# A change to a kernel

A Trainium2 kernel in raw Bass. Each change is traced through the code before it is run; then its result is given, and at the end why.

## The inputs

From the reference program:

~~~python
kernel_name = 'mk_gnn_ffn_d1_gnn_r8_29f4da'
_drawn_inputs = setup_inputs
def setup_inputs(seed: int=0):
    np.random.seed(seed)
    _w = jnp.asarray
    def _rec_inputs():
        import jax
        import jax.numpy as jnp
        _gk = jax.random.key(seed)
        x = -6.415e-05 + 1 * jax.random.normal(jax.random.fold_in(_gk, 1), (1250, 1024), jnp.float32)
        src = jax.random.randint(jax.random.fold_in(_gk, 2), (40000,), 0, 1250, jnp.int32)
        dst = jax.random.randint(jax.random.fold_in(_gk, 3), (40000,), 0, 1250, jnp.int32)
        _o = jnp.argsort(dst, stable=True)
        src = src[_o]
        dst = dst[_o]
        return (x, src, dst)
    x, src, dst = _rec_inputs()
    def _L0_gnn_setup():
        import jax, jax.numpy as jnp
        import numpy as np
        N_NODES = 1250
        N_EDGES = 20000
        DIM = 1024
        key = jax.random.key(seed)
        k1, k2, k3 = jax.random.split(key, 3)
        x = jax.random.normal(k1, (N_NODES, DIM), dtype=jnp.float32)
        edge_index = jax.random.randint(k2, (2, N_EDGES), 0, N_NODES, dtype=jnp.int64)
        W = jax.random.normal(k3, (DIM, DIM), dtype=jnp.float32) * (1.0 / np.sqrt(DIM))
        b = jnp.zeros((DIM,), dtype=jnp.float32)
        return {'x': x, 'edge_index': edge_index, 'W': W, 'b': b}
    _L0_gnn_all = _L0_gnn_setup()
    _L0_gnn_in = {k: v for k, v in _L0_gnn_all.items() if k in ('W', 'b')}
    del _L0_gnn_all
    def _L0_ffn_setup():
        import jax, jax.numpy as jnp
        import numpy as np
        B, N, DIM = (2, 256, 1024)
        HEADS, DIM_HEAD, EXPERTS = (8, 64, 8)
        SCALE = DIM_HEAD ** (-0.5)
        key = jax.random.key(seed)
        ks = jax.random.split(key, 6)
        dim_inner = HEADS * DIM_HEAD
        return {'x': jax.random.normal(ks[0], (B, N, DIM), jnp.float32), 'w_q': jax.random.normal(ks[1], (DIM, dim_inner), jnp.float32) * 0.02, 'w_k': jax.random.normal(ks[2], (DIM, dim_inner), jnp.float32) * 0.02, 'w_gate': jax.random.normal(ks[3], (DIM, HEADS * EXPERTS), jnp.float32) * 0.02, 'value_experts': jax.random.normal(ks[4], (EXPERTS, HEADS, DIM, DIM_HEAD), jnp.float32) * 0.02, 'output_experts': jax.random.normal(ks[5], (EXPERTS, HEADS, DIM_HEAD, DIM), jnp.float32) * 0.02}
    _L0_ffn_all = _L0_ffn_setup()
    _L0_ffn_in = {k: v for k, v in _L0_ffn_all.items() if k in ('w_q', 'w_k', 'w_gate', 'value_experts', 'output_experts')}
    del _L0_ffn_all
    return {'x': x, 'src': src, 'dst': dst, 'L0_gnn_W': _L0_gnn_in['W'], 'L0_gnn_b': _L0_gnn_in['b'], 'L0_ffn_w_q': _L0_ffn_in['w_q'], 'L0_ffn_w_k': _L0_ffn_in['w_k'], 'L0_ffn_w_gate': _L0_ffn_in['w_gate'], 'L0_ffn_value_experts': _L0_ffn_in['value_experts'], 'L0_ffn_output_experts': _L0_ffn_in['output_experts']}
def setup_inputs(seed=0):
    import zlib
    import numpy as np
    out = dict(_drawn_inputs(seed))
    spreads = {'L0_gnn_b': (0.0, 0.1)}
    factors = {'L0_ffn_w_q': 8.0,
     'L0_ffn_w_k': 8.0,
     'L0_ffn_w_gate': 4.557,
     'L0_ffn_value_experts': 4.481,
     'L0_ffn_output_experts': 4.522}
    for name, (base, spread) in spreads.items():
        noise = np.random.default_rng([zlib.crc32(name.encode()), seed]).standard_normal(out[name].shape)
        drawn = base * np.exp(spread * noise) if base else spread * noise
        out[name] = jnp.asarray(drawn.astype(out[name].dtype))
    for name, factor in factors.items():
        out[name] = (out[name] * factor).astype(out[name].dtype)
    return out
~~~

## The kernel

This version passes the check below. Parts that the changes do not touch are left out, as marked.

~~~python
from contextlib import ExitStack
import concourse.bass as bass
from concourse import mybir
F32 = mybir.dt.float32
F32R = mybir.dt.float32r
BF16 = mybir.dt.bfloat16
FP16 = mybir.dt.float16
I32 = mybir.dt.int32
U16 = mybir.dt.uint16
ALU = mybir.AluOpType
ACT = mybir.ActivationFunctionType
AX_X = mybir.AxisListType.X
P = 128
N = 1250
D = 1024
E = 40000
HEADS, DH, EXPERTS = 8, 64, 8
# ... lines 18 to 23 stand in the diff
SCALE = DH ** -0.5
LN_EPS = 1e-5
# ... lines 26 to 28 left out
GROUPS = -(-E // GROUP)
FULL_GROUPS = E // GROUP
REST = E - FULL_GROUPS * GROUP
BLOCK = 32
BLOCKS = NP // BLOCK
KEYS = BLOCK * TILES
BLOCK_KEY = 1024
# ... lines 36 to 54 stand in the diff
    for stage in stages:
        first[stage] = n
        for k, slot in enumerate(SLOTS[stage[0]]):
            before[stage, k] = held.get(slot, -1)
# ... lines 59 to 61 left out
CHUNK_FIRST, CHUNK_BEFORE = plan_chunks()
PER_PAIR = sum(len(SLOTS[s]) for s in EACH)
def chunk_number(stage, p, k):
    if isinstance(p, int):
        return CHUNK_FIRST[stage, p] + k
    return (CHUNK_FIRST[stage, 1] - PER_PAIR + k) + p * PER_PAIR
def chunk_raw(stage, p, k):
    if isinstance(p, int):
        n = CHUNK_FIRST[stage, p] + k
        return n % RAW, n // RAW + 1
    n = CHUNK_FIRST[stage, 1] + k
    return n % RAW, p * (PER_PAIR // RAW) + (n // RAW + 1 - PER_PAIR // RAW)
def chunk_before(stage, p, k):
# ... lines 75 to 84 stand in the diff
    if not isinstance(value, int) or value > 0:
        engine.wait_ge(semaphore, value)
def build(nc, x, src, dst, gnn_w, gnn_b, w_q, w_k, w_gate, value_experts, output_experts, out):
    with ExitStack() as ctx:
        def sem(name):
            return ctx.enter_context(nc.semaphore(name))
# ... lines 91 to 98 left out
        class Region:
            def __init__(self, start):
                self.next = start
            def put(self, name, shape, dtype):
                t = at(name, self.next, shape, dtype)
                size = mybir.dt.size(dtype)
                for s in shape[1:]:
                    size *= s
                self.next += -(-size // 32) * 32
                return t
# ... lines 109 to 114 left out
        raw = r.put("raw", [P, RAW, HALF], F32)
        ident = r.put("ident", [P, P], F32)
# ... lines 117 to 123 stand in the diff
        stats = r.put("stats", [P, 2, 6], F32)
        dinv = r.put("dinv", [P, TILES], F32)
# ... lines 126 to 175 left out
        r = Region(z)
        q_st = [r.put(f"q_st{s}", [P, NP], F32R) for s in range(2)]
        kh_st = [r.put(f"kh_st{s}", [P, NP], F32R) for s in range(2)]
        kl_st = [r.put(f"kl_st{s}", [P, NP], F32R) for s in range(2)]
# ... lines 180 to 186 stand in the diff
        picked = r.put("picked", [P, 2, HALF], F32)
        prob = r.put("prob", [P, 2, NP], F32)
# ... lines 189 to 200 stand in the diff
        logitT = r.put("logitT", [HEADS * EXPERTS, NP], F32)
        g_all = r.put("g_all", [P, TILES * HEADS, EXPERTS], F32)
# ... lines 203 to 205 left out
        bank = ctx.enter_context(nc.psum_tensor("bank", [P, 8, HALF], F32))
# ... lines 207 to 221 left out
        chunk_used = sem("chunk_used")
# ... lines 223 to 234 left out
        held = sem("held")
# ... lines 236 to 251 left out
        x1_out = [sem(f"x1_out{i}") for i in range(2)]
# ... lines 253 to 257 left out
        values_pe = sem("values_pe")
        picked_done = sem("picked_done")
        value_done = sem("value_done")
# ... lines 261 to 267 stand in the diff
        exp_done = sem("exp_done")
        inv_done = sem("inv_done")
        norm_done = sem("norm_done")
        prob_done = sem("prob_done")
        pT_pe = sem("pT_pe")
# ... lines 273 to 281 stand in the diff
        acc_in = [sem(f"acc_in{i}") for i in range(2)]
        acc_done = sem("acc_done")
        block = ctx.enter_context(nc.Block())
        def cols(t, width=P):
            return slice(t * width, (t + 1) * width)
        def load_chunks(eng, stage, p, begin=0, end=KT):
            for k in range(begin, min(end, len(SLOTS[stage]))):
# ... lines 289 to 301 left out
                elif stage in ("O0", "O1"):
                    pair = p - 1
                    of = output_experts[k, bass.ds(2 * pair, 2), :, cols(int(stage[1]), HALF)].rearrange("h c n -> (h c) n")
                else:
                    w = (w_q, w_k)[k // 2]
                    to = to.rearrange("p (k c) -> p k c", k=4)
                    of = w.rearrange("(k p) c -> p k c", p=P)[:, 4 * (k % 2):4 * (k % 2) + 4, bass.ds(P * p, P)]
                eng.dma_start(to, of).then_inc(raw_in[slot], 16)
        def wait_dense(eng, done, stage, p, n, t):
            if t < TILES - 1:
# ... lines 312 to 329 stand in the diff
                    pe.matmul(acc_ap, w_lo, m_hi_ap, start=False, stop=stop)]
        @block.sync
        def _(sp):
            sp.wait_ge(filled, 3)
            for to, of in ((e_dst, dst), (e_dst_hi, dst), (e_src, src)):
                sp.dma_start(to[0:FULL_GROUPS, :], of[0:FULL_GROUPS * GROUP].rearrange("(g q) -> g q", q=GROUP)).then_inc(edges_in, 16)
                sp.dma_start(to[FULL_GROUPS:GROUPS, 0:REST], of[FULL_GROUPS * GROUP:E].rearrange("(g q) -> g q", g=1)).then_inc(edges_in, 16)
# ... lines 337 to 373 left out
            for i in range(2):
                sp.wait_ge(x1_out[i], 16 * TILES // 2)
            sp.wait_ge(agg_pe, TILES)
            for t in range(TILES):
                if t >= 3:
                    sp.wait_ge(xT_pe, TILES + t - 2)
# ... lines 380 to 390 stand in the diff
            def moe_out(p, m, to):
                t, n = m % TILES, m // TILES
                rows = LAST if t == TILES - 1 else P
# ... lines 394 to 411 stand in the diff
            load_chunks(sp, "VB", 0)
# ... lines 413 to 421 stand in the diff
        @block.gpsimd
        def _(pool):
# ... lines 424 to 426 left out
            pool.iota(key_offset[:, :], [[-BLOCK_KEY, BLOCKS]], **exact).then_inc(consts, 1)
# ... lines 428 to 442 left out
            pool.affine_select(out=before_tri[:, :], in_=before_tri[:, :], compare_op=ALU.is_gt, fill=0.0, base=0,
                               pattern=[[1, BLOCKS]], channel_multiplier=-1).then_inc(consts, 1)
            def hold(i):
# ... lines 446 to 452 stand in the diff
            for b in range(BLOCKS):
# ... lines 454 to 456 left out
                with pool.Fori(0, count) as i:
                    g = (first + i).with_bounds(min_val=0, max_val=GROUPS - 1)
                    pool.wait_ge(src_ready, OH_SLOTS * (past + i) + 1)
                    pool.tensor_copy(srel[:, :], modT[:, bass.ds(g, 1), :].rearrange("p a s -> p (a s)")).then_inc(srel_ready, 1)
                    for slot in range(OH_SLOTS):
                        pool.wait_ge(srel_ready, past + i + 1)
                        pool.wait_ge(onehot_used, OH_SLOTS * (past + i) + slot + 1)
                        hold(slot)
                        for s in range(POOL_SUBS):
                            last = pool.tensor_scalar(onehot[:, slot, s, 0:P], iota[:, 0:P],
# ... lines 467 to 483 stand in the diff
        @block.scalar
        def _(act):
# ... lines 486 to 536 left out
            def exps(g, i, w):
                n = 10 * g + i
                act.wait_ge(neg_done, n + 1)
                wait(act, pT_pe, 15 * g + (i // 2) * (i // 2 + 1) // 2)
# ... lines 541 to 543 left out
            def pT_hi_parts(g, s, q):
# ... lines 545 to 601 stand in the diff
                pe.wait_ge(ln_done, n + 1)
                if n >= 2:
                    pe.wait_ge(xT_lo_done, n - 1)
                b = 2 * (n % 2)
# ... lines 606 to 613 stand in the diff
                                 ring_hi[:, place, :], ring_lo[:, place, :], k == 0, k == KT - 1)[-1]
                    if t == TILES - 1:
# ... lines 616 to 621 stand in the diff
                for s in range(SUB):
                    last = pe.transpose(bank[:, 4 + n, cols(s, GROUPS)], of[:, cols(s)], ident[0:GROUPS, 0:GROUPS])
                last.then_inc(table_pe, 1)
# ... lines 625 to 680 left out
            GE = HEADS * EXPERTS
# ... lines 682 to 689 left out
            for t in range(TILES):
                last = pe.transpose(bank[:, 5 + t // 8, cols(t % 8, GE)], logitT[:, cols(t)], ident[0:GE, 0:GE])
                if t == 0:
                    last.then_inc(chunk_used, 1)
            last.then_inc(gate_pe, 1)
            pe.wait_ge(gate_step, 5)
            for t in range(TILES):
# ... lines 697 to 712 stand in the diff
                    to = bank[:, 2 + c // HALF, 0:e - c]
                    lhs = q_st[s][:, cols(i)]
                    pe.matmul(to, lhs, kh_st[s][:, c:e], start=True, stop=False)
                    last = pe.matmul(to, lhs, kl_st[s][:, c:e], start=False, stop=True)
                    if e == w:
                        edge = bank[:, 2 + c // HALF, e - c - 2 * P:e - c]
# ... lines 719 to 765 stand in the diff
                        place = SLOTS["QK"][2 * m + j]
# ... lines 767 to 772 stand in the diff
                                             k == 0, k == KT - 1)[-1]
                        last.then_inc(chunk_used, 1)
            def moe(p):
                for n in range(2):
                    stage = f"O{n}"
                    for t in range(TILES):
                        m = 20 * p + TILES * n + t
# ... lines 780 to 786 stand in the diff
                            if e % 4 == 0:
                                pe.wait_ge(m_lo_done, G + 1)
                            of_three = three(pe, bank[:, t % 2, :], m_hi[:, u, e % 4, :], m_lo[:, u, e % 4, :],
                                             ring_hi[:, place, :], ring_lo[:, place, :], e == 0, e == EXPERTS - 1)
                            last = of_three[-1]
                            if t == TILES - 1 and e == 4:
                                of_three[0].then_inc(chunk_used, 1)
                            if e % 4 == 3:
                                last.then_inc(m_used, 1)
                            elif t == TILES - 1:
                                last.then_inc(chunk_used, 1)
                        if t == TILES - 1:
                            pe.drain().then_inc(chunk_used, 1)
            values_and_attention(0, "VA", 0, None, None)
            qk(0)
# ... lines 802 to 814 stand in the diff
            dve.memset(e_dst[:, :], -(1 << 20)).then_inc(filled, 1)
# ... lines 816 to 983 left out
            chain(dve.tensor_tensor(top_v, g_t[:, :, :], g_m[:, :].unsqueeze(2).broadcast_to(flat), ALU.is_equal), gate_step)
            split_lo(dve, "VA", 0)
# ... lines 986 to 992 stand in the diff
                dve.tensor_tensor(mul, bank[:, t % 2, :].rearrange("p (e c) -> p e c", e=EXPERTS), hot,
                                  ALU.mult).then_inc(picked_done, 1)
                dve.wait_ge(picked_done, n + 1)
                wait(dve, v_step, 3 * g)
                dve.tensor_reduce(v_raw[:, t, :], mul.rearrange("p e c -> p c e"), AX_X, ALU.add).then_inc(value_done, 1)
            def finish_values(g, s):
                dve.wait_ge(value_done, 10 * g + 10)
                if s == 0:
                    wait(dve, pv_pe, 15 * g)
                mine = slice(s * DH, (s + 1) * DH)
                gates = gate[:, :, bass.ds(g, 1)].broadcast_to([P, TILES, DH])
                dve.tensor_tensor(v_raw[:, :, :], v_raw[:, :, :], gates, ALU.mult).then_inc(v_step, 1)
                dve.wait_ge(v_step, 3 * g + 1)
                dve.tensor_copy(v_hi[:, :, mine], v_raw[:, :, :]).then_inc(v_step, 1)
                dve.wait_ge(v_step, 3 * g + 2)
                dve.tensor_tensor(v_lo[:, :, mine], v_raw[:, :, :], v_hi[:, :, mine], ALU.subtract).then_inc(v_step, 1)
            def row_max(g, i, w):
                n = 10 * g + i
                dve.wait_ge(sim_pe, n + 1)
                wait(dve, norm_done, n - 1)
                dve.tensor_reduce(rowstat[:, 2, i % 2:i % 2 + 1],
                                  bank[:, 2:5, :].rearrange("p b c -> p (b c)")[:, 0:w], AX_X, ALU.max).then_inc(max_done, 1)
                dve.wait_ge(max_done, n + 1)
                wait(dve, exp_done, n - 1)
                dve.tensor_scalar(rowstat[:, 0, i % 2:i % 2 + 1], rowstat[:, 2, i % 2:i % 2 + 1], -SCALE, None,
                                  ALU.mult).then_inc(neg_done, 1)
            def row_norm(g, i, w):
                n = 10 * g + i
                one = slice(i % 2, i % 2 + 1)
                dve.wait_ge(exp_done, n + 1)
                dve.wait_ge(neg_done, n + 1)
                dve.reciprocal(rowstat[:, 2, one], rowstat[:, 1, one]).then_inc(inv_done, 1)
                dve.wait_ge(inv_done, n + 1)
                wait(dve, prob_done, n - 1)
                dve.tensor_tensor(rowstat[:, 3, one], rowstat[:, 2, one], gate[:, i, bass.ds(g, 1)],
                                  ALU.mult).then_inc(norm_done, 1)
# ... lines 1029 to 1082 stand in the diff
                    rows = LAST if t == TILES - 1 else P
                    dve.wait_ge(m_used, 2 * M + 2)
                    dve.wait_ge(acc_in[t % 2], 16 * ((p - 1) * 10 + m // 2 + 1))
                    dve.tensor_tensor(acc[0:rows, t % 2, :], acc[0:rows, t % 2, :], bank[0:rows, t % 2, :],
# ... lines 1087 to 1121 stand in the diff
def kernel(**inputs):
    import numpy as _np
# ... lines 1124 to 1136 left out
~~~

## The check

Each version is built for the chip and then run in the instruction-level simulator with its race detector on. The run must end, and the outputs must be finite and agree with the reference within bounds. A version can fail by a data race, a semaphore race, a deadlock, NaN or inf, wrong values, a read of memory that it has not written, or a refusal by the build. The simulator fills memory that was never written with NaN and refuses most reads of bytes that still belong to an earlier tile.

## Change 1, to the kernel above

~~~diff
--- before.py
+++ after.py
@@ -18,6 +18,7 @@
 PAIRS = HEADS // 2
 TILES = -(-N // P)
 NP = TILES * P
+QUADS = TILES // 2
 LAST = N - (TILES - 1) * P
 KT = D // P
 HALF = 512
@@ -36,19 +37,20 @@
 OH_SLOTS = 2
 PART = SUB // OH_SLOTS
 POOL_SUBS = 1
+M_SLOTS = 3
 RING, RAW = 10, 4
 SLOTS = {
     "W0": [0, 1, 2, 3, 4, 5, 6, 7],
     "W1": [8, 9, 0, 1, 2, 3, 4, 5],
     "G": [6],
-    "VA": [0, 1, 2, 3, 4, 5, 6, 7],
-    "O0": [8, 9, 0, 1, 2, 3, 4, 5],
-    "O1": [6, 7, 8, 9, 0, 1, 2, 3],
-    "QK": [4, 5, 6, 7],
-    "VB": [8, 9, 2, 3, 4, 5, 6, 7],
+    "VA": [4, 5, 0, 1, 2, 3, 6, 7],
+    "QK": [8, 9, 4, 5],
+    "O0": [0, 1, 2, 3, 6, 7, 8, 9],
+    "O1": [4, 5, 0, 1, 2, 3, 6, 7],
+    "VB": [8, 9, 0, 1, 2, 3, 6, 7],
 }
 FIRST = [("W0", 0), ("W1", 0), ("G", 0), ("VA", 0), ("QK", 0), ("VB", 0)]
-EACH = ["VA", "O0", "O1", "QK", "VB"]
+EACH = ["VA", "QK", "O0", "O1", "VB"]
 def plan_chunks():
     stages = FIRST + [(s, p) for p in range(1, PAIRS) for s in EACH] + [("O0", PAIRS), ("O1", PAIRS)]
     first, before, held, n = {}, {}, {}, 0
@@ -75,10 +77,7 @@
     if isinstance(p, int):
         return CHUNK_BEFORE[(stage, p), k] + 1
     gap = CHUNK_FIRST[stage, 1] + k - CHUNK_BEFORE[(stage, 1), k]
-    for q in range(2, PAIRS):
-        assert gap == CHUNK_FIRST[stage, q] + k - CHUNK_BEFORE[(stage, q), k] or stage == "VA"
-    if stage == "VA":
-        gap = min(CHUNK_FIRST[stage, q] + k - CHUNK_BEFORE[(stage, q), k] for q in range(1, PAIRS))
+    gap = min(CHUNK_FIRST[stage, q] + k - CHUNK_BEFORE[(stage, q), k] for q in range(1, PAIRS))
     return chunk_number(stage, p, k) - gap + 1
 assert PER_PAIR % RAW == 0
 def wait(engine, semaphore, value):
@@ -117,7 +116,7 @@
         ident_b = r.put("ident_b", [P, P], BF16)
         causal = r.put("causal", [P, 2, 2 * P], BF16)
         rank = r.put("rank", [P, EXPERTS], F32)
-        ones = r.put("ones", [P, P], F32)
+        ones = r.put("ones", [P, BLOCKS], F32)
         mv = r.put("mv", [P, TILES, 2], F32)
         rstd = r.put("rstd", [P, TILES], F32)
         nt = r.put("nt", [P, 4, TILES], F32)
@@ -180,7 +179,8 @@
         v_hi = r.put("v_hi", [P, TILES, P], F32R)
         v_lo = r.put("v_lo", [P, TILES, P], F32R)
         v_raw = r.put("v_raw", [P, TILES, DH], F32)
-        oT = r.put("oT", [P, NP], F32)
+        oT_hi = r.put("oT_hi", [P, NP], F32R)
+        oT_lo = r.put("oT_lo", [P, NP], F32R)
         top = r.put("top", [P, TILES, HEADS * EXPERTS], F32)
         gate = r.put("gate", [P, TILES, HEADS], F32)
         shared_at = r.next
@@ -189,12 +189,12 @@
         pT_hi = r.put("pT_hi", [P, 2, HALF], F32R)
         pT_lo = r.put("pT_lo", [P, 2, HALF], F32R)
         r = Region(shared_at)
-        masked = r.put("masked", [P, 4, P], F32)
-        m_hi = r.put("m_hi", [P, 4, 4, P], F32R)
-        m_lo = r.put("m_lo", [P, 4, 4, P], F32R)
+        m_hi = r.put("m_hi", [P, M_SLOTS, 4, P], F32R)
+        m_lo = r.put("m_lo", [P, M_SLOTS, 4, P], F32R)
         mask = r.put("mask", [P, 2, EXPERTS, P], BF16)
+        q_lo_at = r.next
         acc = r.put("acc", [P, 2, HALF], F32)
-        r = Region(shared_at)
+        r = Region(q_lo_at)
         q_lo = r.put("q_lo", [P, NP], F32R)
         r = Region(z)
         x2in = r.put("x2in", [P, 3, D], F32)
@@ -261,7 +261,8 @@
         v_step = sem("v_step")
         qk_hi = sem("qk_hi")
         qk_lo = sem("qk_lo")
-        qk_in = sem("qk_in")
+        q_in = sem("q_in")
+        k_in = sem("k_in")
         sim_pe = sem("sim_pe")
         max_done = sem("max_done")
         neg_done = sem("neg_done")
@@ -273,9 +274,9 @@
         pT_hi_done = sem("pT_hi_done")
         pT_lo_done = sem("pT_lo_done")
         pv_pe = sem("pv_pe")
+        o_hi = sem("o_hi")
         o_done = sem("o_done")
         mask_in = [sem(f"mask_in{i}") for i in range(2)]
-        masked_done = sem("masked_done")
         m_hi_done = sem("m_hi_done")
         m_lo_done = sem("m_lo_done")
         m_used = sem("m_used")
@@ -312,18 +313,24 @@
                 eng.wait_ge(done, (TILES - 1) * n + t + 1)
             else:
                 eng.wait_ge(chunk_used, chunk_number(stage, p, KT - 1) + 1)
-        def split_hi(act, stage, p):
-            for k, place in enumerate(SLOTS[stage]):
+        def split_hi(act, stage, p, begin=0, end=KT):
+            for k, place in list(enumerate(SLOTS[stage]))[begin:end]:
                 slot, times = chunk_raw(stage, p, k)
                 wait(act, raw_in[slot], times * 16)
                 wait(act, chunk_used, chunk_before(stage, p, k))
                 act.activation(ring_hi[:, place, :], raw[:, slot, :], ACT.Copy).then_inc(chunk_hi, 1)
-        def split_lo(dve, stage, p):
-            for k, place in enumerate(SLOTS[stage]):
+        def split_lo(dve, stage, p, begin=0, end=KT):
+            for k, place in list(enumerate(SLOTS[stage]))[begin:end]:
                 slot, times = chunk_raw(stage, p, k)
                 wait(dve, chunk_hi, chunk_number(stage, p, k) + 1)
                 dve.tensor_tensor(ring_lo[:, place, :], raw[:, slot, :], ring_hi[:, place, :],
                                   ALU.subtract).then_inc(chunk_lo, 1)
+        def due(g, s, i):
+            if i % 2 == 0 and i >= 2:
+                return g, s, i // 2 - 1
+            if i == 0 and s == 1:
+                return g - 1, 0, QUADS - 1
+            return None
         def three(pe, acc_ap, w_hi, w_lo, m_hi_ap, m_lo_ap, start, stop):
             return [pe.matmul(acc_ap, w_hi, m_hi_ap, start=start, stop=False),
                     pe.matmul(acc_ap, w_hi, m_lo_ap, start=False, stop=False),
@@ -380,11 +387,13 @@
                 sp.dma_start(x2in[:, t % 3, :], x1_dram[cols(t), :]).then_inc(x2_in[t % 3], 16)
             def moe_in(p, m):
                 t, n = m % TILES, m // TILES
-                sp.wait_ge(masked_done, (20 * p + m - 1) * 2)
+                sp.wait_ge(m_lo_done, (20 * p + m - 1) * 2)
                 for s in range(2):
                     rows = topT_dram[bass.ds((2 * (p - 1) + s) * EXPERTS, EXPERTS), cols(t)]
                     sp.dma_start(mask[s * DH:(s + 1) * DH, t % 2, :, :],
                                  rows.unsqueeze(0).broadcast_to([DH, EXPERTS, P])).then_inc(mask_in[t % 2], 16)
+                if m == 0 and not isinstance(p, int):
+                    sp.wait_ge(q_in, 32 * p + 32)
                 sp.wait_ge(x1_out[t % 2], (5 + (p - 1) * 10 + m // 2) * 16)
                 rows = LAST if t == TILES - 1 else P
                 sp.dma_start(acc[0:rows, t % 2, :], x1_dram[t * P:t * P + rows, cols(n, HALF)]).then_inc(acc_in[t % 2], 16)
@@ -394,18 +403,22 @@
                 sp.wait_ge(acc_done, 20 * p + m + 1)
                 sp.dma_start(to[t * P:t * P + rows, cols(n, HALF)], acc[0:rows, t % 2, :]).then_inc(x1_out[t % 2], 16)
             def moe(p, to):
-                load_chunks(sp, "O0", p, 0, RAW)
+                last = isinstance(p, int)
+                load_chunks(sp, "O0", p)
+                load_chunks(sp, "O1", p, 0, RAW)
                 sp.wait_ge(pv_pe, (2 * p) * 15)
-                if not (isinstance(p, int) and p == PAIRS):
+                if not last:
                     sp.wait_ge(v_step, (2 * p + 1) * 3)
                 moe_in(p, 0)
-                load_chunks(sp, "O0", p, RAW)
-                load_chunks(sp, "O1", p, 0, RAW)
                 for m in range(2 * TILES):
                     if m < 2 * TILES - 1:
                         moe_in(p, m + 1)
                     if m == TILES - 1:
                         load_chunks(sp, "O1", p, RAW)
+                    if not last and m == TILES:
+                        load_chunks(sp, "VB", p, 0, RAW)
+                    if not last and m == 2 * TILES - 1:
+                        load_chunks(sp, "VB", p, RAW)
                     moe_out(p, m, to)
             load_chunks(sp, "VA", 0)
             load_chunks(sp, "QK", 0)
@@ -413,9 +426,8 @@
             sp.wait_ge(topT_out, 16)
             with sp.Fori(1, PAIRS) as p:
                 load_chunks(sp, "VA", p)
+                load_chunks(sp, "QK", p)
                 moe(p, x1_dram)
-                load_chunks(sp, "QK", p)
-                load_chunks(sp, "VB", p)
             moe(PAIRS, out)
             for i in range(2):
                 sp.wait_ge(x1_out[i], (5 + PAIRS * 10) * 16)
@@ -446,7 +458,7 @@
                 return pool.tensor_tensor(scratch[:, i:i + 1], ident[:, 0:1], ident[:, 0:1], ALU.add)
             pool.wait_ge(consts, 14)
             for i, (semaphore, start) in enumerate((
-                    (masked_done, 40), (m_hi_done, 40), (m_lo_done, 40), (m_used, 40),
+                    (m_hi_done, 40), (m_lo_done, 40), (m_used, 40),
                     (acc_done, 20))):
                 pool.memset(scratch[:, 3 + i:4 + i], 0.0).then_inc(semaphore, start)
             pool.wait_ge(table_in, 16)
@@ -467,17 +479,19 @@
                                                       srel[:, PART * slot + s:PART * slot + s + 1], None, ALU.is_equal)
                         last.then_inc(src_ready, 1)
             def stack_halves(p):
-                pool.wait_ge(qk_lo, 4 * p + 4)
-                if not isinstance(p, int):
-                    pool.wait_ge(held, p)
-                hold(OH_SLOTS).then_inc(held, 1)
                 low, high = slice(0, DH), slice(DH, P)
-                for to, of in (
-                    (q_st[0][high, :], q_lo[low, :]), (kh_st[0][high, :], kh_st[0][low, :]),
-                    (kl_st[0][high, :], kl_st[0][low, :]), (q_st[1][low, :], q_lo[high, :]),
-                    (kh_st[1][low, :], kh_st[1][high, :]), (kl_st[1][low, :], kl_st[1][high, :]),
-                ):
-                    pool.dma_start(to, of).then_inc(qk_in, 16)
+                for m, copies in enumerate((
+                    ((q_st[0][high, :], q_lo[low, :]), (q_st[1][low, :], q_lo[high, :])),
+                    ((kh_st[0][high, :], kh_st[0][low, :]), (kl_st[0][high, :], kl_st[0][low, :]),
+                     (kh_st[1][low, :], kh_st[1][high, :]), (kl_st[1][low, :], kl_st[1][high, :])))):
+                    pool.wait_ge(qk_lo, 4 * p + 2 * m + 2)
+                    if not isinstance(p, int):
+                        pool.wait_ge(held, 2 * p + m)
+                    elif m == 1:
+                        pool.wait_ge(held, 1)
+                    hold(OH_SLOTS).then_inc(held, 1)
+                    for to, of in copies:
+                        pool.dma_start(to, of).then_inc((q_in, k_in)[m], 16)
             stack_halves(0)
             with pool.Fori(1, PAIRS) as p:
                 stack_halves(p)
@@ -545,57 +559,64 @@
                 for j in range(q + 1):
                     n = 15 * g + q * (q + 1) // 2 + j
                     b = (15 * s + q * (q + 1) // 2 + j) % 2
+                    if s == 0 and q == 0:
+                        for i in range(2):
+                            act.wait_ge(x1_out[i], (5 * g + 5) * 16)
                     act.wait_ge(pT_pe, n + 1)
                     wait(act, pv_pe, n - 1)
                     act.activation(pT_hi[:, b, :], bank[:, 5 + b, :], ACT.Copy).then_inc(pT_hi_done, 1)
+            def o_hi_part(g, s, q):
                 act.wait_ge(pv_pe, 15 * g + (q + 1) * (q + 2) // 2)
+                if s == 0 and q == 0:
+                    act.wait_ge(m_lo_done, 20 * g + 40)
                 part = slice(s * DH, (s + 1) * DH)
                 side = (s + q) % 2
-                act.activation(oT[part, cols(q, 2 * P)], bank[part, 7, cols(side, 2 * P)], ACT.Copy).then_inc(o_done, 1)
-            def attention(g, s):
-                if s == 0:
-                    act.wait_ge(masked_done, 20 * g + 40)
-                    act.wait_ge(m_used, 20 * g + 40)
-                    act.wait_ge(qk_in, 48 * g + 96)
+                act.activation(oT_hi[part, cols(q, 2 * P)], bank[part, 7, cols(side, 2 * P)], ACT.Copy).then_inc(o_hi, 1)
+            def attention(g, s, beside=None):
                 for i in range(TILES):
+                    ready = due(g, s, i)
+                    if ready:
+                        pT_hi_parts(*ready)
+                    if i == 0 and s == 0:
+                        act.wait_ge(m_used, 20 * g + 40)
+                        act.wait_ge(acc_done, 10 * g + 20)
                     exps(g, i, (i // 2 + 1) * 2 * P)
-                    if i % 2:
-                        pT_hi_parts(g, s, i // 2)
-            def qk_hi_parts(p):
-                for m in range(2):
-                    act.wait_ge(chunk_used, chunk_number("QK", p, 2 * m + 1) + 1)
-                    b = 2 + 3 * m
-                    for s in range(2):
-                        part = slice(s * DH, (s + 1) * DH)
-                        to = (q_st, kh_st)[m][s]
-                        act.activation(to[part, :], bank[part, b:b + 3, :].rearrange("p b c -> p (b c)")[:, 0:NP],
-                                       ACT.Copy).then_inc(qk_hi, 1)
-            def pair(p):
-                if not isinstance(p, int):
-                    attention(2 * p - 1, 1)
-                    split_hi(act, "O0", p)
-                    moe_hi_half(p, 0)
-                    split_hi(act, "O1", p)
-                    moe_hi_half(p, 1)
-                split_hi(act, "QK", p)
-                qk_hi_parts(p)
+                    if ready:
+                        o_hi_part(*ready)
+                    if i == TILES - 2 and beside:
+                        split_hi(act, *beside, 0, 2)
+                if beside:
+                    split_hi(act, *beside, 2)
+            def qk_hi_parts(p, m):
+                act.wait_ge(chunk_used, chunk_number("QK", p, 2 * m + 1) + 1)
+                b = 2 + 3 * m
+                for s in range(2):
+                    part = slice(s * DH, (s + 1) * DH)
+                    to = (q_st, kh_st)[m][s]
+                    act.activation(to[part, :], bank[part, b:b + 3, :].rearrange("p b c -> p (b c)")[:, 0:NP],
+                                   ACT.Copy).then_inc(qk_hi, 1)
+            split_hi(act, "QK", 0)
+            qk_hi_parts(0, 0)
+            qk_hi_parts(0, 1)
+            split_hi(act, "VB", 0)
+            attention(0, 0)
+            with act.Fori(1, PAIRS) as p:
+                split_hi(act, "VA", p)
+                attention(2 * p - 1, 1, ("QK", p))
+                pT_hi_parts(2 * p - 1, 1, QUADS - 1)
+                o_hi_part(2 * p - 1, 1, QUADS - 1)
+                split_hi(act, "O0", p, 0, 6)
+                qk_hi_parts(p, 0)
+                split_hi(act, "O0", p, 6)
+                qk_hi_parts(p, 1)
+                split_hi(act, "O1", p)
                 split_hi(act, "VB", p)
                 attention(2 * p, 0)
-            def moe_hi_half(p, half):
-                for n in range(20 * half, 20 * half + 20):
-                    G = 40 * p + n
-                    act.wait_ge(masked_done, G + 1)
-                    act.wait_ge(m_used, G - 3)
-                    act.activation(m_hi[:, n % 4, :, :], masked[:, :, :], ACT.Copy).then_inc(m_hi_done, 1)
-            pair(0)
-            with act.Fori(1, PAIRS) as p:
-                split_hi(act, "VA", p)
-                pair(p)
             attention(2 * PAIRS - 1, 1)
+            pT_hi_parts(2 * PAIRS - 1, 1, QUADS - 1)
+            o_hi_part(2 * PAIRS - 1, 1, QUADS - 1)
             split_hi(act, "O0", PAIRS)
-            moe_hi_half(PAIRS, 0)
             split_hi(act, "O1", PAIRS)
-            moe_hi_half(PAIRS, 1)
         @block.tensor
         def _(pe):
             def transposes(n, tiles_in):
@@ -606,8 +627,9 @@
                 for k in range(KT):
                     last = pe.transpose(bank[:, b + k // 4, cols(k % 4)], tiles_in[:, (n % TILES) % 3, cols(k)], ident[:, :])
                 last.then_inc(xT_pe, 1)
-            def dense(stage, p, t, acc_ap, done):
+            def dense(stage, p, t, acc_ap, done, ready=None):
                 for k, place in enumerate(SLOTS[stage]):
+                    attend_step(ready, k)
                     if t == 0:
                         pe.wait_ge(chunk_lo, chunk_number(stage, p, k) + 1)
                     last = three(pe, acc_ap, xT_hi[:, k, cols(t)], xT_lo[:, k, cols(t)],
@@ -616,6 +638,38 @@
                         last.then_inc(chunk_used, 1)
                 if t < TILES - 1:
                     last.then_inc(done, 1)
+            def attend_step(ready, k):
+                if ready is None:
+                    return
+                g, s, q = ready
+                if k <= q:
+                    n = 15 * g + q * (q + 1) // 2 + k
+                    b = (15 * s + q * (q + 1) // 2 + k) % 2
+                    if k == 0:
+                        pe.wait_ge(prob_done, 10 * g + 2 * q + 2)
+                if 2 <= k <= q + 2:
+                    side = (s + q) % 2
+                    rows = slice(0, DH) if s == 0 else slice(0, P)
+                    o = bank[rows, 7, cols(side, 2 * P)]
+                    j = k - 2
+                    nj = 15 * g + q * (q + 1) // 2 + j
+                    bj = (15 * s + q * (q + 1) // 2 + j) % 2
+                    if j == 0:
+                        pe.wait_ge(v_step, 3 * g + 3)
+                        wait(pe, o_done, 5 * g + q - 1)
+                    pe.wait_ge(pT_lo_done, nj + 1)
+                    for jj in range(2):
+                        u = 2 * j + jj
+                        last = three(pe, o, v_hi[:, u, rows], v_lo[:, u, rows], pT_hi[:, bj, cols(jj, 2 * P)],
+                                     pT_lo[:, bj, cols(jj, 2 * P)], u == 0, u == 2 * q + 1)[-1]
+                    last.then_inc(pv_pe, 1)
+                if k <= q:
+                    wait(pe, pT_lo_done, n - 1)
+                    for jj in range(2):
+                        for i in range(2):
+                            last = pe.transpose(bank[:, 5 + b, (2 * jj + i) * P:(2 * jj + i + 1) * P],
+                                                prob[:, i, cols(2 * k + jj)], ident[:, :])
+                    last.then_inc(pT_pe, 1)
             pe.wait_ge(consts, 14)
             pe.wait_ge(table_ready, 1)
             for n, of in enumerate((f_key, f_src)):
@@ -697,16 +751,16 @@
                 last = pe.transpose(bank[0:GE, 2 + t // 4, cols(t % 4)], top[:, t, :], ident[:, :])
             last.then_inc(gate_pe, 1)
             pe.wait_ge(gate_act, 3)
-            def values_tile(g, stage, p, t):
+            def values_tile(g, stage, p, t, ready):
                 n = 10 * g + t
                 wait(pe, picked_done, n - 1)
-                dense(stage, p, t, bank[:, t % 2, :], values_pe)
+                dense(stage, p, t, bank[:, t % 2, :], values_pe, ready)
             def sim_row(g, s, i):
                 n = 10 * g + i
                 w = (i // 2 + 1) * 2 * P
-                if i == 0:
-                    if s == 0:
-                        pe.wait_ge(qk_in, 48 * g + 96)
+                if i == 0 and s == 0:
+                    pe.wait_ge(q_in, 16 * g + 32)
+                    pe.wait_ge(k_in, 32 * g + 64)
                 wait(pe, exp_done, n)
                 for c in range(0, w, HALF):
                     e = min(w, c + HALF)
@@ -719,47 +773,17 @@
                         last = pe.matmul(edge, ident_b[:, :], causal[:, i % 2, :], start=False, stop=True,
                                          skip_group_check=True)
                 last.then_inc(sim_pe, 1)
-            def attend(g, s, q):
-                pe.wait_ge(prob_done, 10 * g + 2 * q + 2)
-                side = (s + q) % 2
-                rows = slice(0, DH) if s == 0 else slice(0, P)
-                o = bank[rows, 7, cols(side, 2 * P)]
-                def products(j):
-                    n = 15 * g + q * (q + 1) // 2 + j
-                    b = (15 * s + q * (q + 1) // 2 + j) % 2
-                    pe.wait_ge(pT_lo_done, n + 1)
-                    for jj in range(2):
-                        u = 2 * j + jj
-                        last = three(pe, o, v_hi[:, u, rows], v_lo[:, u, rows], pT_hi[:, b, cols(jj, 2 * P)],
-                                     pT_lo[:, b, cols(jj, 2 * P)], u == 0, u == 2 * q + 1)[-1]
-                    last.then_inc(pv_pe, 1)
-                for j in range(q + 1):
-                    n = 15 * g + q * (q + 1) // 2 + j
-                    b = (15 * s + q * (q + 1) // 2 + j) % 2
-                    wait(pe, pT_lo_done, n - 1)
-                    for jj in range(2):
-                        for i in range(2):
-                            last = pe.transpose(bank[:, 5 + b, (2 * jj + i) * P:(2 * jj + i + 1) * P],
-                                                prob[:, i, cols(2 * j + jj)], ident[:, :])
-                    last.then_inc(pT_pe, 1)
-                    if j == 0:
-                        pe.wait_ge(v_step, 3 * g + 3)
-                        wait(pe, o_done, 5 * g + q - 1)
-                    else:
-                        products(j - 1)
-                products(q)
             def values_and_attention(gv, stage, p, ga, sa):
                 for t in range(TILES):
                     if ga is not None:
                         sim_row(ga, sa, t)
-                    values_tile(gv, stage, p, t)
-                    if ga is not None and t % 2:
-                        attend(ga, sa, t // 2)
-            def qk(p):
+                    values_tile(gv, stage, p, t, due(ga, sa, t) if ga is not None else None)
+            def qk(p, ready=None):
                 for m in range(2):
                     b = 2 + 3 * m
                     if m == 0:
                         wait(pe, exp_done, 20 * p)
+                    else:
                         wait(pe, pT_lo_done, 30 * p)
                         wait(pe, o_done, 10 * p)
                     for j in range(2):
@@ -767,6 +791,8 @@
                         pe.wait_ge(chunk_lo, chunk_number("QK", p, 2 * m + j) + 1)
                         for kk in range(4):
                             k = 4 * j + kk
+                            if m == 0:
+                                attend_step(ready, k)
                             for c, w in ((0, HALF), (HALF, HALF), (2 * HALF, NP - 2 * HALF)):
                                 last = three(pe, bank[:, b + c // HALF, 0:w], ring_hi[:, place, cols(kk)],
                                              ring_lo[:, place, cols(kk)], xT_hi[:, k, c:c + w], xT_lo[:, k, c:c + w],
@@ -780,7 +806,7 @@
                         pe.wait_ge(acc_done, m - 1)
                         for e in range(EXPERTS):
                             G = 2 * m + e // 4
-                            u = (2 * (TILES * n + t) + e // 4) % 4
+                            u = (2 * (TILES * n + t) + e // 4) % M_SLOTS
                             place = SLOTS[stage][e]
                             if t == 0:
                                 pe.wait_ge(chunk_lo, chunk_number(stage, p, e) + 1)
@@ -802,13 +828,15 @@
             values_and_attention(1, "VB", 0, 0, 0)
             with pe.Fori(1, PAIRS) as p:
                 values_and_attention(2 * p, "VA", p, 2 * p - 1, 1)
+                qk(p, (2 * p - 1, 1, QUADS - 1))
                 moe(p)
-                qk(p)
                 values_and_attention(2 * p + 1, "VB", p, 2 * p, 0)
-            for i in range(TILES):
-                sim_row(2 * PAIRS - 1, 1, i)
-                if i % 2:
-                    attend(2 * PAIRS - 1, 1, i // 2)
+            for i in range(TILES + 1):
+                if i < TILES:
+                    sim_row(2 * PAIRS - 1, 1, i)
+                ready = due(2 * PAIRS - 1, 1, i)
+                for k in range(QUADS + 2):
+                    attend_step(ready, k)
             moe(PAIRS)
         @block.vector
         def _(dve):
@@ -986,7 +1014,10 @@
             dve.wait_ge(topT_out, 16)
             def pick(g, t, stage, p):
                 n = 10 * g + t
-                wait_dense(dve, values_pe, stage, p, g, t)
+                if stage == "VB" and t == TILES - 1 and not isinstance(p, int):
+                    dve.wait_ge(chunk_used, chunk_number("VA", p + 1, 0))
+                else:
+                    wait_dense(dve, values_pe, stage, p, g, t)
                 wait(dve, value_done, n - 1)
                 hot = top[:, t, bass.ds(g * EXPERTS, EXPERTS)].unsqueeze(2).broadcast_to([P, EXPERTS, DH])
                 mul = picked[:, t % 2, :].rearrange("p (e c) -> p e c", e=EXPERTS)
@@ -1029,54 +1060,62 @@
                 dve.wait_ge(norm_done, n + 1)
                 dve.tensor_scalar(prob[:, i % 2, 0:w], prob[:, i % 2, 0:w], rowstat[:, 3, one], None,
                                   ALU.mult).then_inc(prob_done, 1)
-            def pT_lo_parts(g, s, q):
-                for j in range(q + 1):
-                    n = 15 * g + q * (q + 1) // 2 + j
-                    b = (15 * s + q * (q + 1) // 2 + j) % 2
-                    dve.wait_ge(pT_hi_done, n + 1)
-                    dve.tensor_tensor(pT_lo[:, b, :], bank[:, 5 + b, :], pT_hi[:, b, :], ALU.subtract).then_inc(pT_lo_done, 1)
-            def values_and_attention(gv, sv, p, ga, sa):
-                stage = ("VA", "VB")[sv]
-                for t in range(TILES):
-                    if ga is not None:
-                        w = (t // 2 + 1) * 2 * P
-                        row_max(ga, t, w)
-                        if t >= 1:
-                            pick(gv, t - 1, stage, p)
-                        row_norm(ga, t, w)
-                        if t % 2:
-                            pT_lo_parts(ga, sa, t // 2)
-                    elif t >= 1:
-                        pick(gv, t - 1, stage, p)
-                pick(gv, TILES - 1, stage, p)
-                finish_values(gv, sv)
-            def qk_lo_parts(p):
-                for m in range(2):
-                    for s in range(2):
-                        part = slice(s * DH, (s + 1) * DH)
-                        dve.wait_ge(qk_hi, 4 * p + 2 * m + s + 1)
-                        if m == 0:
-                            dve.wait_ge(m_used, 40 * p + 40)
-                        hi, lo = ((q_st[s], q_lo), (kh_st[s], kl_st[s]))[m]
-                        b = 2 + 3 * m
-                        dve.tensor_tensor(lo[part, :], bank[part, b:b + 3, :].rearrange("p b c -> p (b c)")[:, 0:NP],
-                                          hi[part, :], ALU.subtract).then_inc(qk_lo, 1)
-            def moe_half(p, half):
+            def pT_lo_part(g, s, q, j):
+                n = 15 * g + q * (q + 1) // 2 + j
+                b = (15 * s + q * (q + 1) // 2 + j) % 2
+                dve.wait_ge(pT_hi_done, n + 1)
+                dve.tensor_tensor(pT_lo[:, b, :], bank[:, 5 + b, :], pT_hi[:, b, :], ALU.subtract).then_inc(pT_lo_done, 1)
+            def o_lo_part(g, s, q):
+                part = slice(s * DH, (s + 1) * DH)
+                side = (s + q) % 2
+                dve.wait_ge(o_hi, 5 * g + q + 1)
+                dve.tensor_tensor(oT_lo[part, cols(q, 2 * P)], bank[part, 7, cols(side, 2 * P)],
+                                  oT_hi[part, cols(q, 2 * P)], ALU.subtract).then_inc(o_done, 1)
+            def attention(g, s, values=None, following=None):
+                for i in range(TILES):
+                    w = (i // 2 + 1) * 2 * P
+                    row_max(g, i, w)
+                    ready = due(g, s, i)
+                    if ready:
+                        pT_lo_part(*ready, 0)
+                    if values and i >= 1:
+                        pick(values[0], i - 1, *values[1:])
+                    if ready:
+                        for j in range(1, ready[2] + 1):
+                            pT_lo_part(*ready, j)
+                    row_norm(g, i, w)
+                    if ready:
+                        o_lo_part(*ready)
+                    if i == TILES - 2 and following:
+                        split_lo(dve, *following, 0, 2)
+                if following:
+                    split_lo(dve, *following, 2)
+            def last_rows(g):
+                for j in range(QUADS):
+                    pT_lo_part(g, 1, QUADS - 1, j)
+                o_lo_part(g, 1, QUADS - 1)
+            def qk_lo_parts(p, m):
+                for s in range(2):
+                    part = slice(s * DH, (s + 1) * DH)
+                    dve.wait_ge(qk_hi, 4 * p + 2 * m + s + 1)
+                    hi, lo = ((q_st[s], q_lo), (kh_st[s], kl_st[s]))[m]
+                    b = 2 + 3 * m
+                    dve.tensor_tensor(lo[part, :], bank[part, b:b + 3, :].rearrange("p b c -> p (b c)")[:, 0:NP],
+                                      hi[part, :], ALU.subtract).then_inc(qk_lo, 1)
+            def moe_half(p, half, following=None):
                 def make(m):
+                    t = m % TILES
                     for u in range(2):
                         n = 2 * m + u
                         G = 40 * p + n
                         if u == 0:
                             dve.wait_ge(mask_in[m % 2], 32 * ((p - 1) * 10 + m // 2 + 1))
+                        if n == 0:
                             dve.wait_ge(o_done, 10 * p)
-                        dve.wait_ge(m_hi_done, G)
-                        dve.wait_ge(m_lo_done, G)
-                        t = m % TILES
-                        dve.tensor_tensor(masked[:, :, :], oT[:, cols(t)].unsqueeze(1).broadcast_to([P, 4, P]),
-                                          mask[:, t % 2, 4 * u:4 * u + 4, :], ALU.mult).then_inc(masked_done, 1)
-                        dve.wait_ge(m_hi_done, G + 1)
-                        dve.tensor_tensor(m_lo[:, n % 4, :, :], masked[:, :, :], m_hi[:, n % 4, :, :],
-                                          ALU.subtract).then_inc(m_lo_done, 1)
+                        dve.wait_ge(m_used, G if n == 0 else G - M_SLOTS + 1)
+                        for oT, to, done in ((oT_hi, m_hi, m_hi_done), (oT_lo, m_lo, m_lo_done)):
+                            dve.tensor_tensor(to[:, n % M_SLOTS, :, :], oT[:, cols(t)].unsqueeze(1).broadcast_to([P, 4, P]),
+                                              mask[:, t % 2, 4 * u:4 * u + 4, :], ALU.mult).then_inc(done, 1)
                 def add(m):
                     t = m % TILES
                     M = 20 * p + m
@@ -1087,35 +1126,46 @@
                                       ALU.add).then_inc(acc_done, 1)
                 for t in range(TILES):
                     m = half * TILES + t
-                    make(m)
+                    if m == 0:
+                        make(m)
+                    if m < 2 * TILES - 1:
+                        make(m + 1)
                     if t >= 1:
                         add(m - 1)
+                    if t == TILES - 2 and following:
+                        split_lo(dve, *following, 0, 2)
+                if following:
+                    split_lo(dve, *following, 2)
                 add(half * TILES + TILES - 1)
-            values_and_attention(0, 0, 0, None, None)
+            for t in range(TILES):
+                pick(0, t, "VA", 0)
+            finish_values(0, 0)
             split_lo(dve, "QK", 0)
-            qk_lo_parts(0)
+            qk_lo_parts(0, 0)
+            qk_lo_parts(0, 1)
             split_lo(dve, "VB", 0)
-            values_and_attention(1, 1, 0, 0, 0)
+            attention(0, 0, (1, "VB", 0))
             with dve.Fori(1, PAIRS) as p:
                 split_lo(dve, "VA", p)
-                values_and_attention(2 * p, 0, p, 2 * p - 1, 1)
-                split_lo(dve, "O0", p)
-                moe_half(p, 0)
-                split_lo(dve, "O1", p)
-                moe_half(p, 1)
-                split_lo(dve, "QK", p)
-                qk_lo_parts(p)
-                split_lo(dve, "VB", p)
-                values_and_attention(2 * p + 1, 1, p, 2 * p, 0)
-            for i in range(TILES):
-                w = (i // 2 + 1) * 2 * P
-                row_max(2 * PAIRS - 1, i, w)
-                row_norm(2 * PAIRS - 1, i, w)
-                if i % 2:
-                    pT_lo_parts(2 * PAIRS - 1, 1, i // 2)
+                pick(2 * p - 1, TILES - 1, "VB", p - 1)
+                finish_values(2 * p - 1, 1)
+                attention(2 * p - 1, 1, (2 * p, "VA", p), ("QK", p))
+                pick(2 * p, TILES - 1, "VA", p)
+                last_rows(2 * p - 1)
+                split_lo(dve, "O0", p, 0, 6)
+                qk_lo_parts(p, 0)
+                finish_values(2 * p, 0)
+                split_lo(dve, "O0", p, 6)
+                qk_lo_parts(p, 1)
+                moe_half(p, 0, ("O1", p))
+                moe_half(p, 1, ("VB", p))
+                attention(2 * p, 0, (2 * p + 1, "VB", p))
+            pick(2 * PAIRS - 1, TILES - 1, "VB", PAIRS - 1)
+            finish_values(2 * PAIRS - 1, 1)
+            attention(2 * PAIRS - 1, 1)
+            last_rows(2 * PAIRS - 1)
             split_lo(dve, "O0", PAIRS)
-            moe_half(PAIRS, 0)
-            split_lo(dve, "O1", PAIRS)
+            moe_half(PAIRS, 0, ("O1", PAIRS))
             moe_half(PAIRS, 1)
 _INS = ["x", "src", "dst", "L0_gnn_W", "L0_gnn_b", "L0_ffn_w_q", "L0_ffn_w_k", "L0_ffn_w_gate",
         "L0_ffn_value_experts", "L0_ffn_output_experts"]
~~~

### Trace

1. Hunks in order.
- Constants: `QUADS` = 5 and `M_SLOTS = 3`. `SLOTS` and `EACH` put QK before O0. `chunk_before` takes the minimum gap for all stages.
- Layout: `ones` narrows to `BLOCKS` columns. `oT` becomes `oT_hi`/`oT_lo`, `masked` goes, `m_hi`/`m_lo` have three slots, and `q_lo` starts where `acc` starts.
- Semaphores: `qk_in` splits into `q_in`/`k_in`, `o_hi` is added, `masked_done` is removed.
- Helpers: `split_hi`/`split_lo` get ranges, and `due` is new.
- SP: `moe_in` waits on `m_lo_done` and `q_in`. `moe` loads O0 whole, then part of O1, and later VB. QK moves before `moe`.
- Pool: seeds four semaphores, and `stack_halves` runs in two groups.
- ACT: `moe_hi_half` goes. Attention trails by a quad, with `o_hi_part`.
- PE: `attend_step` is interleaved into `dense` and `qk`, and `u` is taken modulo 3.
- DVE: `o_lo_part` is new. `moe_half` makes m_hi and m_lo directly, one tile further ahead. Picks are reordered.

2. Do the shared bytes collide? Relative to `shared_at`: picked 0-4096, prob 4096-14336, pT_hi 14336-18432, pT_lo 18432-22528. In the other view: m_hi 0-6144, m_lo 6144-12288, mask 12288-16384, acc 16384-20480, q_lo 16384-21504.
q_lo is written after `qk_hi`, which waits for the QK chunk 1 use. The last `attend_step` products come at k = 6, before the k = 7 matmul that signals it, so the pT reads are over.
acc is loaded after `sp.wait_ge(q_in, 32 * p + 32)`, and two copies per pair give exactly 32. That closes q_lo against acc.
The mask load waits `pv_pe` = 30p, after the last read of prob and pT_hi.

3. Do prob and pT return safely after the MoE? ACT waits `m_used` 20g+40, which is 40p+40 for g = 2p. That is the seed of 40 plus 40 per pair. `acc_done` 10g+20 = 20p+20 also fits. `pT_hi_parts` waits for both x1_out semaphores at (10p+5)*16, which covers the stores that read acc.

4. Pool copies. `held` reaches 1, then 2 for p = 0. At p = 1 the waits are 2 and 3. `sim_row` with g = 2p waits `q_in` 32p+32 and `k_in` 64p+64. Two and four copies of 16 per pair supply those values.

5. Three m slots. Product n uses slot n % 3, and PE uses `(2 * (TILES * n + t) + e // 4) % M_SLOTS`, the same index. The previous user is n-3, whose completion brings `m_used` to G-2, and the code waits `G - M_SLOTS + 1` = G-2. At n = 0 it waits G = 40p, so every slot is free.
PE waits only on `m_lo_done`. m_hi is issued just before m_lo on the strict FIFO of VectorE, so nothing here points to an early read.

6. Mask slot reuse. `moe_in(p, m)` waits `m_lo_done` at 40p+2m-2. After make(m-2) the count is 40p+2(m-2)+2, the same value. The reuse is ordered, and the removed `masked_done` has a matching replacement.

7. Does the longer lead of `make` still fit SP's issue order? Take p = 1. The DVE lines are `if m == 0: make(m)`, `if m < 2 * TILES - 1: make(m + 1)`, then `if t >= 1: add(m - 1)`. So DVE issues make(0), make(1), make(2), add(0), make(3), add(1).
SP issues `moe_in(p, 0)`. Its loop then runs `moe_in(p, m + 1)` before `moe_out(p, m, to)`, giving moe_in(0), moe_in(1), moe_out(0), moe_in(2), moe_out(1).

8. The values for those instructions. Each `moe_in` adds 32 to `mask_in[t % 2]`. After moe_in(0) `mask_in[0]` is 32, and after moe_in(1) `mask_in[1]` is 32. make(0) needs 32 on slot 0 and make(1) needs 32 on slot 1, and both get it.
make(1) with n = 3 also needs `m_used` ≥ 41, the first half of PE tile 0. Tile 0 waits `acc_done` 19 against the seed 20, and its O0 chunks have been split. It proceeds.
make(2) runs `dve.wait_ge(mask_in[m % 2], 32 * ((p - 1) * 10 + m // 2 + 1))`, which is `mask_in[0]` ≥ 64. Only moe_in(1, 2) can supply the second 32.

9. Can SP reach moe_in(1, 2)? Before it stands moe_out(1, 0) with `sp.wait_ge(acc_done, 20 * p + m + 1)`, which is 21. `acc_done` is 20 from Pool's seed, since p = 1 is the first MoE pair. The increment to 21 comes from add(0), and DVE issues add(0) only after make(2).
SP therefore waits for add(0), add(0) stands behind make(2), and make(2) waits for SP's moe_in(2). No other queue increments `mask_in` or `acc_done` there. The cycle is closed, whatever the DMA timing.
The old order, make(1) then add(0), needed only moe_in(1), so it had no such cycle.

10. Is this point reached? Attention for g = 1 on DVE needs QK p = 1 chunks only at its end. SP issues VA, QK, O0 and four O1 chunks before `moe_in`.
`qk` m = 1 waits `pT_lo_done` 30 and `o_done` 10, both supplied by `last_rows(1)`, which precedes the `qk_lo_parts` calls. `finish_values(2, 0)` waits `pv_pe` 30, reached in PE's `qk` m = 0. SP's `v_step` wait of 9 is met by it. All engines come to the MoE of pair 1.

11. Other places. The late last VB `pick` in the loop waits `chunk_used` at the number of VA chunk 0 of the next pair, so every VB use is counted. PSUM banks 5-7 are overwritten by `qk` m = 1 only after `o_done` 10p. The lines using the narrowed `ones` are left out.

12. Weighing. The layout, slot counts and semaphore totals hold where printed. The certain fault is the cycle in pair 1: `mask_in[0]` ≥ 64 on DVE against `acc_done` ≥ 21 on SP. It does not depend on schedule. No earlier race or refusal was found in the printed lines. The forecast is a hang.

Verdict before the run: it deadlocks (chance of passing: 3 in 100).

### Result

The version deadlocked.

~~~text
DeadlockException: Deadlock detected!
simulate(): machine quiescent with 6 timeline(s) still parked — deadlock:
  Core 0: DVE waits for SP, SP waits for DVE.
  The program has branches, so an instruction said to be still to come may never run.
  Core 0: DVE is stuck at I-16217 (RegisterAlu, just before kernel.py:1117): mask_in0 (Sem178) is 32 and must be >= 64. SP I-520 (DMACopy, kernel.py:393) adds 16 on each pass of its loop, and SP is stuck in that loop at I-561; 39 more instructions would add to it.
  Core 0: SP is stuck at I-561 (DMACopy, kernel.py:404): acc_done (Sem185) is 20 and must be >= 21. DVE I-16236 (TensorTensor, kernel.py:1125) would add 1, but comes 8 instructions after I-16217, where DVE is stuck; 39 more instructions would add to it.
  Core 0: ACT is stuck at I-4420 (Activation, kernel.py:321): chunk_used (Sem115) is 49 and must be >= 50. PE I-9078 (Matmult, kernel.py:337) adds 1 on each pass of its loop, and PE is stuck in that loop at I-17987; 51 more instructions would add to it.
  Core 0: PE is stuck at I-17987 (FusedRegOps, just before kernel.py:335): acc_done (Sem185) is 20 and must be >= 21. DVE I-16236 (TensorTensor, kernel.py:1125) would add 1, but comes 8 instructions after I-16217, where DVE is stuck; 39 more instructions would add to it.
  Core 0: PL is stuck at I-3670 (RegisterAlu, just before kernel.py:458): qk_lo (Sem162) is 8 and must be >= 10. DVE I-16142 (TensorTensor, kernel.py:1103) adds 1 on each pass of its loop, and DVE is stuck in that loop at I-16217; 3 more instructions would add to it.
~~~

## Trying a fix

Step 9 found it: `mask_in0` at 32 of 64 is DVE in make(2), `acc_done` at 20 of 21 is SP in moe_out(1, 0). Mask loads must lead `moe_out`, while `acc` loads cannot; splitting `moe_in` keeps the lookahead. Bank 0's early VB reuse also needs an `acc_done` wait.

~~~diff
--- before.py
+++ after.py
@@ -386,6 +386,6 @@
                     sp.wait_ge(xT_pe, TILES + t - 2)
                 sp.dma_start(x2in[:, t % 3, :], x1_dram[cols(t), :]).then_inc(x2_in[t % 3], 16)
-            def moe_in(p, m):
-                t, n = m % TILES, m // TILES
+            def moe_mask(p, m):
+                t = m % TILES
                 sp.wait_ge(m_lo_done, (20 * p + m - 1) * 2)
                 for s in range(2):
@@ -393,4 +393,6 @@
                     sp.dma_start(mask[s * DH:(s + 1) * DH, t % 2, :, :],
                                  rows.unsqueeze(0).broadcast_to([DH, EXPERTS, P])).then_inc(mask_in[t % 2], 16)
+            def moe_in(p, m):
+                t, n = m % TILES, m // TILES
                 if m == 0 and not isinstance(p, int):
                     sp.wait_ge(q_in, 32 * p + 32)
@@ -410,8 +412,12 @@
                 if not last:
                     sp.wait_ge(v_step, (2 * p + 1) * 3)
+                moe_mask(p, 0)
+                moe_mask(p, 1)
                 moe_in(p, 0)
                 for m in range(2 * TILES):
                     if m < 2 * TILES - 1:
                         moe_in(p, m + 1)
+                    if m < 2 * TILES - 2:
+                        moe_mask(p, m + 2)
                     if m == TILES - 1:
                         load_chunks(sp, "O1", p, RAW)
@@ -831,4 +837,5 @@
                 qk(p, (2 * p - 1, 1, QUADS - 1))
                 moe(p)
+                pe.wait_ge(acc_done, 20 * p + 19)
                 values_and_attention(2 * p + 1, "VB", p, 2 * p, 0)
             for i in range(TILES + 1):
~~~

Mask m+2 now stands ahead of `moe_out` of m, and its own wait is for make(m), so make(2) gets 64 before moe_out(1, 0). Three slots suffice: n = 5 needs PE tile 1, which needs only the seed 20. The deadlock hid another risk: VB chunk 0 is split before add(18), so PE could overwrite bank 0 while add(18) still reads it; 20p+19 orders that, and add(18) needs only tile 18. Unreached later pairs and the in-order reliance on `m_lo_done` remain risks. Chance of passing: 77 in 100.

The patched version passed the check.

The run confirms that the deadlock is gone and the outputs agree (simulator; the patched version was not run on a chip). The split cures it and keeps `make(m + 1)` ahead. "Mask loads must lead `moe_out`" holds for that DVE order only; adding first would also break the cycle. The `20 * p + 19` wait was not tested alone, so its need rests on the code; where it stands it also holds back the first `sim_row` of that stage, which writes bank 2 and not bank 0.

## Why change 1 failed

The deciding rule comes from the code: a queue cannot reach an increment that stands behind its own unmet wait. Before the change, DVE ran make(1) and then add(0), which needed only `moe_in(1, 1)`, so SP's order was sufficient. The same waits would hang a chip (not run); the page "Debugging Trainium Hangs" of the Trainium skill lists unsatisfiable semaphore waits as a cause of hangs.

The trace in hindsight. The forecast of a hang was right. Steps 7 to 9 decided it. Step 10's claim that all engines come to the MoE of pair 1 is borne out: PE had reached tile m = 22, so step 8's `m_used` ≥ 41 was met. Step 11 looked at other places, but not at bank 0 between add(18) and the first VB tile, which the patch also orders. Step 11 left the narrowed `ones` open; the patched version keeps it and passes.

To carry over. When a change makes one engine prepare further ahead before it retires an item, list the other queue's issue order and check that the input for the new look-ahead item is issued before that queue waits for the retirement.
